# A change to a kernel

A Trainium2 kernel in raw Bass. Each change is traced through the code before it is run; then its result is given, and at the end why.

## The inputs

The reference program's inputs, by name, type and shape:

~~~text
x: float32 [4, 512, 512]
ctx_1024: float32 [4, 512, 256]
L0_xattn_in_proj_w: float32 [512, 256]
L0_xattn_conv_w: float32 [512, 4]
L0_xattn_conv_b: float32 [512]
L0_xattn_x_proj_w: float32 [48, 512]
L0_xattn_dt_proj_w: float32 [512, 16]
L0_xattn_dt_proj_b: float32 [512]
L0_xattn_A_log: float32 [512, 16]
L0_xattn_D: float32 [512]
L0_ffn_w1: float32 [2048, 512]
L0_ffn_w2: float32 [512, 2048]
L1_xattn_Wq: float32 [512, 2048]
L1_xattn_Wk: float32 [256, 2048]
L1_xattn_Wv: float32 [256, 2048]
L1_xattn_Wo: float32 [2048, 512]
L1_xattn_gq: float32 [128]
L1_xattn_gk: float32 [128]
L1_ffn_gate: float32 [8, 512]
L1_ffn_expert_bias: float32 [8]
L1_ffn_w1: float32 [8, 256, 512]
L1_ffn_w2: float32 [8, 512, 256]
L1_ffn_w3: float32 [8, 256, 512]
L1_ffn_shared_w1: float32 [256, 512]
L1_ffn_shared_w2: float32 [512, 256]
L1_ffn_shared_w3: float32 [256, 512]
~~~

## The kernel

This version passes the check below. Parts that the changes do not touch are left out, as marked.

~~~python
import concourse.bass as bass
from concourse import mybir
from contextlib import ExitStack
F32 = mybir.dt.float32
BF16 = mybir.dt.bfloat16
I32 = mybir.dt.int32
ALU = mybir.AluOpType
ACT = mybir.ActivationFunctionType
AX = mybir.AxisListType
RMAX = bass.bass_isa.ReduceOp.max
# ... lines 11 to 16 stand in the diff
DI, DS, DC, DR = 512, 16, 4, 16
EC = DI // P
HID = 2048
HG, HK = HID // 512, HID // P
H, D = 16, 128
GH = 2
NG = H // GH
GW = GH * D
# ... lines 25 to 29 left out
SCALE = float(D) ** -0.5
# ... lines 31 to 34 left out
assert NB >= (2 * B * L + E_ * (P - 1)) // P and NB % 4 == 0
REGION = B * L + P
RT = {"e": (0, E_), "j": (E_, NB), "q": (E_ + NB, B * L // P), "r": (E_ + NB + B * L // P, NB)}
RT_COLS = E_ + NB + B * L // P + NB
# ... lines 39 to 43 left out
RING = {"F1": "px", "F2": "px", "W": "px", "POST": "px", "TERN": "px",
        "A": "py", "CV": "py", "XQ": "py", "B": "py", "F2T": "py", "C": "py", "AP": "py"}
SEG_SIZE = {"A": 2, "XQ": 4, "F1": 4, "B": 2, "F2T": 4, "F2": 1, "C": 4, "AP": 4, "W": NG * (2 + GH), "POST": 4, "TERN": 5 * TC}
CV_PARTS = [(0, 3), (3, EC)]
# ... lines 48 to 63 left out
U_TURN = 2
G_FIRST = NG - U_TURN
U_FIRST = G_FIRST * (B - 1)
# ... lines 67 to 70 left out
def program(nc, t):
    ctx = ExitStack()
    with ctx:
        def sb(name, shape, dt=F32):
            return ctx.enter_context(nc.sbuf_tensor(name, shape, dt))
        def sem(name):
            return ctx.enter_context(nc.semaphore(name))
        bc_dram = nc.dram_tensor("bc_dram", (2 * DS, L), F32).ap()
        x3_dram = nc.dram_tensor("x3_dram", (B, L, DM), F32).ap()
        xg_dram = nc.dram_tensor("xg_dram", (E_ * REGION, DM), BF16).ap()
        og_dram = nc.dram_tensor("og_dram", (NB * P, DM), BF16).ap()
        kt_dram = nc.dram_tensor("kt_dram", (U_ALL, P, GH, L), F32).ap()
# ... lines 83 to 92 left out
        conv_w = sb("conv_w", [P, EC, DC])
        conv_b = sb("conv_b", [P, EC])
        dt_b = sb("dt_b", [P, EC])
        d_skip = sb("d_skip", [P, EC])
        a_neg = sb("a_neg", [P, EC, DS])
        xpT = sb("xpT", [P, EC, DR + 2 * DS])
        dtT = sb("dtT", [DR, DI])
        ipT = sb("ipT", [P, CC, DI])
# ... lines 101 to 111 left out
        xnT = sb("xnT", [P, NC, L])
        ctx_att = sb("ctx_att", [P, CC, L])
        SSM_W = 7 * EC * L
        arena = sb("arena", [P, SSM_W])
        def part(at, w):
            return arena[:, at:at + EC * w].rearrange("p (e w) -> p e w", e=EC)
        u = part(0, L)
        delta = part(EC * L, L)
        du = part(2 * EC * L, L)
# ... lines 121 to 128 stand in the diff
        xn = hbuf[:, 0].rearrange("p (t d) -> p t d", t=NT)
        pT = hbuf[:, :, :].rearrange("p h (k q) -> p h k q", k=NT)
        oT = sb("oT", [P, GH, L])
        ftmp = oT[:]
        v_ext = sb("v_ext", [P, NT, GH, D + 1])
        v_sb, v_ones = v_ext[:, :, :, 0:D], v_ext[:, :, :, D]
        v_flat = v_ext[:].rearrange("p t h w -> p (t h w)")[:, 0:NT * GW]
        xqT = v_flat.bitcast(BF16).rearrange("p (c q) -> p c q", c=NC)
        qk_raw = sb("qk_raw", [P, 2, NT, GW])
# ... lines 138 to 140 left out
        qkT = sb("qkT", [P, 2, GH, L])
# ... lines 142 to 144 left out
        dsum = sb("dsum", [P, 2, L])
# ... lines 146 to 156 left out
        bc_first = [bc, xnT[:].rearrange("p (i w) q -> p i w q", i=GH)]
        fsc = sb("fsc", [P, 2, 5, NT])
        wk = sb("wk", [P, CC, GW])
        wq = sb("wq", [P, NC, GW])
        wv = sb("wv", [P, CC, GW])
        wo = sb("wo", [P, GH, DM])
# ... lines 163 to 171 left out
        sz_first = hbuf[:, 0].rearrange("p (e q) -> p e q", e=EC)
# ... lines 173 to 177 left out
        arena_bf = arena[:, :].bitcast(BF16)
# ... lines 179 to 182 left out
        s_w1 = arena[:, at0:at0 + MW].rearrange("p (c m) -> p c m", c=NC)
        s_w3 = wq[:, :, :]
        s_w2 = wo[:, :, :]
        x3 = [xs[:], ws1[:].rearrange("p (t d) -> p t d", t=NT), bc[:].rearrange("p i w q -> p (i w) q"), xc[:]]
# ... lines 187 to 191 left out
        spare = [t[:].rearrange("p c w -> p (c w)") for t in (ctx_att, wk, wv)]
# ... lines 193 to 199 left out
        before = view(0, 640, "t e", t=B * NT + 1, e=E_)
# ... lines 201 to 233 left out
        px = [ctx.enter_context(nc.psum_tensor(f"px{i}", [P, 512], F32)) for i in range(2)]
        pp = [ctx.enter_context(nc.psum_tensor(f"pp{i}", [P, 512], F32)) for i in range(2)]
# ... lines 236 to 238 left out
        acc = [pp[0], pp[1], ps[0], ps[1]]
# ... lines 240 to 244 left out
        turned_scores = [hbuf[0:E_, 1, 1024 + i * L:1024 + (i + 1) * L] for i in range(2)]
# ... lines 246 to 263 left out
        px_full = [sem("px_full0"), sem("px_full1")]
# ... lines 265 to 269 left out
        bc_in = [sem("bc_in0"), sem("bc_in1")]
# ... lines 271 to 274 left out
        exp_done = [sem("exp_done0"), sem("exp_done1")]
        dbu_done = [sem("dbu_done0"), sem("dbu_done1")]
        scan_done = [sem("scan_done0"), sem("scan_done1")]
        hc_done = [sem("hc_done0"), sem("hc_done1")]
# ... lines 279 to 281 left out
        ln_step = sem("ln_step")
        ln_pow = sem("ln_pow")
        fq_step = sem("fq_step")
        gelu_done = sem("gelu_done")
        hq_step = sem("hq_step")
# ... lines 287 to 292 stand in the diff
        ps_full = [sem("ps_full0"), sem("ps_full1")]
        p_exp = sem("p_exp")
        sq_done = sem("sq_done")
        kt_in = sem("kt_in")
        k_stored = [sem("k_stored0"), sem("k_stored1")]
# ... lines 298 to 300 left out
        o2_full = [sem("o2_full0"), sem("o2_full1")]
# ... lines 302 to 345 left out
        rings = {"px": (px, px_full, px_drained), "py": (ps, py_full, py_drained)}
        def at(turn_, seg, j):
            halves, off = turn_
            banks, full, drained = rings[RING[seg[0]]]
            use = off[seg] + j
            return banks[use % 2][:], full[use % 2], drained[use % 2], halves[RING[seg[0]]] + use // 2 + 1
        def wait_drained(eng, turn_, seg, js):
            for j in js:
                _, _, drained, n = at(turn_, seg, j)
                eng.wait_ge(drained, n)
        def units_before(b):
            return b * U_TURN + U_FIRST
# ... lines 358 to 366 left out
        def w_at(turn_, g, k):
            halves, off = turn_
            assert off[("W", 0)] % 2 == 0 and k < 2
            return k, halves["px"] + off[("W", 0)] // 2 + g * W_HALF + 2
# ... lines 371 to 373 left out
        def unit_at(b, i):
            return units_before(b) + i, b * NG + (i if b == B - 1 else G_FIRST + i)
# ... lines 376 to 378 left out
        def bc_of(s, g, i):
            if s is FIRST_SCAN:
                j, odd = g
                return bc_first[odd][:, i], (bc_odd_in if odd else bc_in)[i], 16 * j + 16
            return bc[:, i], bc_in[i], 16 * ((s - 1) * NG + g) + 16 * (NG // 2) + 16
# ... lines 384 to 387 left out
        dram = t
        def first_unit(n):
            return n, n // G_FIRST * NG + n % G_FIRST
# ... lines 391 to 397 left out
        def is_first(g):
            return isinstance(g, int) and g == 0
        def is_last(g):
            return isinstance(g, int) and g == NG - 1
# ... lines 402 to 412 left out
        def _(sp):
            small = [(ident, dram["ident"]), (ident_bf, dram["ident_bf"]), (minus_bf, dram["minus_bf"]), (tri, dram["tri"]),
                     (conv_w, dram["conv_w"].rearrange("(e p) k -> p e k", p=P)),
                     (a_neg, dram["A_log"].rearrange("(e p) n -> p e n", p=P)),
                     (xpT, dram["xpT"].rearrange("(e p) k -> p e k", p=P)),
                     (dtT, dram["dtT"]), (earlier, dram["earlier"]), (rt, dram["rt"]),
                     (gateT, dram["gateT"].rearrange("(c p) e -> p c e", p=P)),
                     (conv_b, dram["conv_b"].rearrange("(e p) -> p e", p=P)),
                     (dt_b, dram["dt_b"].rearrange("(e p) -> p e", p=P)),
                     (d_skip, dram["D"].rearrange("(e p) -> p e", p=P)),
                     (gate_b, dram["gate_b"].rearrange("(o e) -> o e", o=1).broadcast_to((P, E_)))]
            def constants():
                for dst, src in small:
                    sp.dma_start(dst[:], src, allow_slow_non_contiguous=True).then_inc(const_in, 16)
                for i, name in enumerate(("gq", "gk")):
                    sp.dma_start(gains[:, i:i + 1], dram[name].rearrange("(p o) -> p o", o=1)).then_inc(const_in, 16)
            def bc_store(s, turn_):
# ... lines 430 to 436 stand in the diff
                    bc_load(bc[:, i], bc_in[i], i)
            def bc_load(dst, in_, n):
                src = bc_dram.rearrange("(w n) l -> n w l", w=2)[n].rearrange("(o w) l -> o w l", o=1)
                sp.dma_start(dst, src.broadcast_to((P, 2, L))).then_inc(in_, 16)
            def w_load(which, g):
                name, dst, s, chunk = {"k": ("Wk", wk, wk_in, CC), "q": ("Wq", wq, wq_in, NC), "v": ("Wv", wv, wv_in, CC)}[which]
                src = dram[name].rearrange("(c p) w -> p c w", p=P)
                sp.dma_start(dst[:], src[:, :, bass.ds(g * GW, GW)]).then_inc(s, 16)
            def ctx_load(b):
                sp.dma_start(ctx_att[:], dram["ctxT"][b].rearrange("(c p) l -> p c l", p=P)).then_inc(ctx_att_in, 16)
            def k_dma(n, G, groups, stage, g_next, ctx_next=None):
                bank, at_ = k_at(n, groups, "KT", 1)
                sp.wait_ge(pp_full[bank], at_)
                if g_next is not None:
                    w_load("k", g_next)
                if ctx_next is not None:
# ... lines 453 to 459 left out
            def wo_load(g):
                src = dram["Wo"].rearrange("(g h p) d -> g p h d", h=GH, p=P)
                sp.dma_start(wo[:], src[g]).then_inc(wo_in, 16)
            def w_stage(r, i, which):
                if which == 1:
                    src = dram["w1"].rearrange("(r t p) d -> r p t d", t=4, p=P)[r]
                else:
                    src = dram["w2"].rearrange("(r t p) d -> r p t d", t=1, p=P)[r - HG]
                sp.dma_start(stage[i].rearrange("p (t d) -> p t d", t=4 if which == 1 else 1), src).then_inc(stage_in[i], 16)
            sp.dma_start(ctx_ssm[:], dram["ctxT"][0].rearrange("(c p) l -> p c l", p=P)).then_inc(ctx_ssm_in, 16)
            sp.dma_start(ipT[:], dram["ipT"].rearrange("(c p) e -> p c e", p=P)).then_inc(ip_in, 16)
# ... lines 471 to 473 left out
            sp.dma_start(xs[:], dram["x"][0].rearrange("(t p) d -> p t d", p=P)).then_inc(x_in, 16)
# ... lines 475 to 481 left out
            for i in range(GH):
                bc_load(bc_first[1][:, i], bc_odd_in[i], GH + i)
            def first_dma(n):
                _, G = first_unit(n)
                ends = n % G_FIRST == G_FIRST - 1
                k_dma(n, G, 0, k_stage_first[n % 2], G_FIRST if n == U_FIRST - 1 else (n + 1) % G_FIRST,
# ... lines 488 to 490 left out
            for r in range(TC):
                for n in round_units(r):
                    first_dma(n)
                if r + 2 < TC:
                    for i in range(GH):
                        sp.wait_ge(hc_done[i], r + 2)
                        bc_load(bc_first[r % 2][:, i], (bc_odd_in if r % 2 else bc_in)[i], (r + 2) * GH + i)
# ... lines 498 to 504 left out
            wo_load(0)
            w_load("q", 0)
            def turn(b, off, scan):
                turn_ = turn_of(b, off)
# ... lines 509 to 515 stand in the diff
                for i in range(2):
                    sp.wait_ge(k_stored[i], 16 * (units_after(b) // 2))
                _, full, _, n = at(turn_, ("F2T", NT - 1), 3)
                sp.wait_ge(full, n)
                kt_load(b * NG)
# ... lines 521 to 526 stand in the diff
                    sp.wait_ge(pp_full[bank], n)
                    if nxt is not None:
                        w_load("q", nxt)
                    elif not scan:
                        sp.dma_start(s_w3, dram["s_w3T"].rearrange("(c p) m -> p c m", p=P)).then_inc(sw_in, 16)
                    sp.wait_ge(v_full[1], G + 1)
                    if nxt is not None:
                        w_load("v", nxt)
# ... lines 535 to 562 stand in the diff
                    sp.wait_ge(o2_added[i], b * NG + NG + 1)
                if scan:
                    wo_load(0)
                    sp.dma_start(x3_dram[b].rearrange("(t p) d -> p t d", p=P), xc[:]).then_inc(x3_stored, 16)
            for_batches(turn)
            sp.dma_start(s_w2, dram["s_w2T"].rearrange("(m p) d -> p m d", p=P)).then_inc(sw_in, 16)
            def row_values(ap):
                _, values = nc.values_load_multi_w_load_instructions(
                    ap, engines=[mybir.EngineType.SP], min_val=0, max_val=E_ * REGION - P,
                    skip_runtime_bounds_check_because="rows are worked out from counts of at most B * L tokens an expert")
# ... lines 573 to 602 left out
            for b in range(B):
                for k in range(NT):
                    sp.wait_ge(fin_step, NT * b + k + 1)
                    sp.dma_start(dram["out"][b].rearrange("(t p) d -> p t d", p=P)[:, k, :], x3[b][:, k]).then_inc(out_stored, 16)
            sp.wait_ge(out_stored, 16 * B * NT)
        @block.gpsimd
        def _(pool):
# ... lines 610 to 613 left out
            def diagonals(s):
                if s == 0:
                    pool.wait_ge(const_in, 16 * 17)
                else:
                    for i in range(GH):
                        pool.wait_ge(hc_done[i], s * NG + 1)
                taps = conv_w[:].rearrange("p e (k o) -> p (e k) o", o=1)
                nc.gpsimd.tensor_tensor(diag, ident[:].rearrange("p (o m) -> p o m", o=1).broadcast_to((P, EC * DC, P)),
                                        taps.broadcast_to((P, EC * DC, P)), ALU.mult).then_inc(diag_done, 1)
# ... lines 623 to 634 left out
            def key_rms(end, groups, cols):
# ... lines 636 to 638 left out
                dst, src = cols(rms_k), cols(ssv_k)
                half = minus_half[:, 0:1].rearrange("p (o n) -> p o n", o=1).broadcast_to(tuple(src.shape))
                nc.gpsimd.tensor_tensor(dst, src, half, ALU.pow).then_inc(rms_k_done, 1)
# ... lines 642 to 652 left out
            def turn(b, off, scan):
# ... lines 654 to 663 left out
                if not scan:
# ... lines 665 to 667 left out
                    nc.gpsimd.dma_start(s_w1, dram["s_w1T"].rearrange("(c p) m -> p c m", p=P)).then_inc(mw_in, 16)
                def expert_load(e):
                    for dst, name in ((m_up[:, :, :, 0], "m_w1T"), (m_up[:, :, :, 1], "m_w3T"), (m_w2, "m_w2T")):
                        src = dram[name].rearrange("e (c p) m -> e p c m", p=P)
                        nc.gpsimd.dma_start(dst[:, e], src[e]).then_inc(mw_in, 16)
                def group(g):
                    G = b * NG + g
                    row_rms(G)
                    if is_first(g):
# ... lines 677 to 710 left out
        def _(act):
            def scan_a(s, turn_, part_):
                for e in range(2 * part_, 2 * part_ + 2):
                    bank, full, drained, n = at(turn_, ("A", e // 2), e % 2)
                    act.wait_ge(full, n)
                    nc.scalar.activation(xin[:, e], bank, ACT.Copy).then_inc(drained, 1)
            def scan_silu(s, turn_, es):
                for e in es:
                    part_ = 0 if e < CV_PARTS[0][1] else 1
                    bank, full, drained, n = at(turn_, ("CV", part_), e - CV_PARTS[part_][0])
                    act.wait_ge(full, n)
                    nc.scalar.activation(u[:, e], bank, ACT.Silu, bias=conv_b[:, e:e + 1]).then_inc(drained, 1)
# ... lines 723 to 732 stand in the diff
                    act.wait_ge(full, n)
                    nc.scalar.activation(delta[:, e], bank, ACT.Identity, bias=dt_b[:, e:e + 1]).then_inc(drained, 1)
            def softplus_abs(turn_):
                wait_drained(act, turn_, ("C", 0), range(2, 4))
                nc.scalar.activation(hb[0], delta, ACT.Abs).then_inc(sp_act, 1)
            def softplus_exp(s):
                act.wait_ge(sp_act, 3 * s + 1)
                nc.scalar.activation(dA[0], hb[0], ACT.Exp, scale=-1.0).then_inc(sp_act, 1)
            def softplus_ln(s):
                act.wait_ge(bc_stored, 16 * s + 16)
                act.wait_ge(sp_act, 3 * s + 2)
                nc.scalar.activation(dA[1], dA[0], ACT.Ln, bias=ones[:, 0:1]).then_inc(sp_act, 1)
            def d_times_u(s):
                act.wait_ge(sp_step, 5 * s + 5)
                for e in range(EC):
                    nc.scalar.activation(u[:, e], u[:, e], ACT.Copy, scale=d_skip[:, e:e + 1]).then_inc(ud_done, 1)
            def decay(s, g, i):
                S = s * NG + g
                if is_first(g):
                    act.wait_ge(sp_step, 5 * s + 4)
                act.wait_ge(scan_done[i], 4 * S + 4)
                for e in range(EC):
                    nc.scalar.activation(dA[i][:, e], delta[:, e], ACT.Exp, scale=a_neg[:, e, bass.ds(g * GH + i, 1)]).then_inc(exp_done[i], 1)
            def gate_silu(s, call):
# ... lines 757 to 761 left out
                for e in range(EC):
                    nc.scalar.activation((dA[0] if s else sz_first)[:, e], xs[:, e], ACT.Silu, bias=ln_nm[:, 0, e:e + 1],
# ... lines 764 to 774 left out
            def w_out(j, i, which, qs):
                r = j * 2 + i
                if 0 in qs:
                    bank, n = tern_at(j, i, 0)
                    act.wait_ge(px_full[bank], n)
                    if which == 1:
                        nc.scalar.activation(ws1[:, bass.ds(r * 512, 512)], px[bank][:], ACT.Copy).then_inc(px_drained[bank], 1)
                    else:
                        nc.scalar.activation(ws2[:, bass.ds((r - HG) * P, P)], px[bank][:, 0:P], ACT.Copy).then_inc(px_drained[bank], 1)
                for q in qs:
                    bank, n = tern_at(j, i, q + 1)
                    act.wait_ge(px_full[bank], n)
                    if which == 1:
                        dst, src = w1t[:, q, bass.ds(r * 512, 512)], px[bank][:]
                    else:
                        dst = w2t[:, 4 * q:4 * q + 4, bass.ds((r - HG) * P, P)]
                        src = px[bank][:].rearrange("p (k d) -> p k d", k=4)
                    nc.scalar.activation(dst, src, ACT.Copy).then_inc(px_drained[bank], 1)
            def k_out(n, groups, stage, k_sq):
                for h in range(GH):
                    bank, at_ = k_at(n, groups, "KT", h)
                    act.wait_ge(pp_full[bank], at_)
                    nc.scalar.activation(k_sq[:, h], pp[bank][:], ACT.Square).then_inc(k_squares, 1)
# ... lines 798 to 801 left out
                    nc.scalar.activation(stage[:, h], pp[bank][:], ACT.Copy, scale=kgain[:, 0:1]).then_inc(pp_drained[bank], 1)
            def k_sums_out(n, G, groups, h):
# ... lines 804 to 807 left out
                nc.scalar.activation(ssv_k[:, bass.ds(G * (GH * NT) + h * NT, NT)], pp[bank][:, 0:NT], ACT.Identity, bias=eps[:, 0:1],
                                     scale=1.0 / D).then_inc(pp_drained[bank], 1)
# ... lines 810 to 813 left out
            def ctx_load(s):
                act.dma_start(ctx_ssm[:], dram["ctxT"][s].rearrange("(c p) l -> p c l", p=P)).then_inc(ctx_ssm_in, 16)
# ... lines 816 to 866 left out
            for i in range(GH):
                act.wait_ge(hc_done[i], TC + 1)
            k_out(unit_at(0, 0)[0], 0, k_stage_turn[0], k_sq_turn)
            k_sums_out(*unit_at(0, 0), 0, 0)
            def turn(b, off, scan):
                turn_ = turn_of(b, off)
                def rounded(seg, j, dst):
                    bank, full, drained, n = at(turn_, seg, j)
                    act.wait_ge(full, n)
                    nc.scalar.activation(dst, bank.rearrange("p (c q) -> p c q", c=4), ACT.Identity, bias=minus_magic[:, 0:1]).then_inc(drained, 1)
# ... lines 877 to 944 left out
                def xn_out():
                    for i in range(2):
                        act.wait_ge(k_stored[i], units_after(b) // 2 * 16)
                    for k in range(NT):
                        bank, full, drained, n = at(turn_, ("AP", 0), k)
                        act.wait_ge(full, n)
                        nc.scalar.activation(xnT[:, :, k * P:(k + 1) * P], bank.rearrange("p (c q) -> p c q", c=NC), ACT.Copy).then_inc(drained, 1)
                def group(g):
                    G = b * NG + g
                    def v_rows_out():
                        for j in range(2):
                            act.wait_ge(v_full[j], G + 1)
                            nc.scalar.activation(v_sb[:, 2 * j:2 * j + 2], ps[j][:].rearrange("p (t h d) -> p t h d", t=2, h=GH),
                                                 ACT.Copy).then_inc(v_out[j], 1)
# ... lines 959 to 966 left out
                    def mean_squares(j):
                        act.wait_ge(sq_done, G * (NT * GH) + (j + 1) * (2 * GH))
                        nc.scalar.activation(ssv[:, j], ss[:, j], ACT.Identity, bias=eps[:, 0:1], scale=1.0 / D).then_inc(ssv_done, 1)
                    def q_out(j):
                        act.wait_ge(rms_done, G * 2 + j + 1)
                        bank, _ = pp_at(G, units_after(b), "Q", j)
                        for h in range(GH):
                            for i in range(2):
                                k = 2 * j + i
                                m = nc.scalar.activation(qraw[:, k, h * D:(h + 1) * D], pp[bank][:, i * GW + h * D:i * GW + (h + 1) * D],
                                                         ACT.Copy, scale=rms[:, j, h, i:i + 1])
# ... lines 978 to 981 left out
                    def qT_out(h):
                        bank, n = pp_at(G, units_after(b), "QT", h)
                        act.wait_ge(pp_full[bank], n)
                        nc.scalar.activation(qT[:, h], pp[bank][:], ACT.Copy).then_inc(pp_drained[bank], 1)
# ... lines 986 to 991 left out
                    def o_scale(G, g, h):
                        act.wait_ge(rden_done, 2 * (G * GH + h) + 2)
                        bank, _ = d_at(turn_, g, h)
                        for k in range(NT - 1):
                            nc.scalar.activation(o_rows[:, h, k], o_bank[h][:, k * (D + 1):k * (D + 1) + D], ACT.Copy,
                                                 scale=rden[:, h, k:k + 1]).then_inc(o_scaled, 1)
                        nc.scalar.activation(o_rows[:, h, NT - 1], px[bank][:, 0:D], ACT.Copy, scale=rden[:, h, NT - 1:NT]).then_inc(px_drained[bank], 1)
                    def o_out(G, h):
                        act.wait_ge(o_turned, G * GH + h + 1)
                        nc.scalar.activation(oT[:, h], o_bank[h][:], ACT.Copy).then_inc(o_copied, 1)
# ... lines 1002 to 1004 left out
                    if is_first(g):
# ... lines 1006 to 1013 left out
                    else:
                        o_out(G - 1, 0)
                        o_scale(G - 1, g - 1, 1)
# ... lines 1017 to 1026 left out
                    for h in range(GH):
                        qT_out(h)
                    if is_first(g):
                        act.wait_ge(rms_k_done, b + 3)
                    exps(0)
# ... lines 1032 to 1040 stand in the diff
                        o_out(G, 1)
                for_groups(act, group)
                if scan:
                    if b + 2 < B:
                        ctx_load(b + 2)
# ... lines 1046 to 1049 left out
            def xt_out(b, k):
                act.wait_ge(xt_full, b * NT + k + 1)
                nc.scalar.activation(xnT_moe[b][:, :, k * P:(k + 1) * P], xt_bank[k % 2][:].rearrange("p (c q) -> p c q", c=NC),
                                     ACT.Copy).then_inc(xt_drained, 1)
# ... lines 1054 to 1058 left out
            def scores_out(b):
# ... lines 1060 to 1062 left out
                nc.scalar.activation(gl[:, b % 2, 0].rearrange("p t e -> p (t e)"), pp[b % 2][:, 0:NT * E_], ACT.Copy).then_inc(scored, 1)
            def routed_out(b, ss=range(2)):
# ... lines 1065 to 1067 left out
                for s in ss:
                    for k in range(NT):
                        nc.scalar.activation(routed[b % 2][:, s, k], xn_moe[b][:, k], ACT.Copy,
# ... lines 1071 to 1101 left out
            def block_out(j, slot, q, turns, head):
# ... lines 1103 to 1105 left out
                nc.scalar.activation(oblk[q], pp[slot][:], ACT.Copy).then_inc(bo_out, 1)
# ... lines 1107 to 1123 left out
        def _(dve):
            for s, n in ((px_full[0], HALF_START["px"]), (px_full[1], HALF_START["px"]), (px_drained[0], HALF_START["px"]),
# ... lines 1126 to 1137 left out
            V.tensor_scalar(shift[:], gains[:, 3:4], -float(D) ** 0.5, SAFE, ALU.mult, ALU.add).then_inc(gain_step, 1)
            dve.wait_ge(gain_step, 4)
            V.tensor_scalar(shift[:], shift[:], 0.0, None, ALU.min).then_inc(gain_step, 1)
            def ternary(j, i, which):
# ... lines 1142 to 1145 left out
                dve.wait_ge(px_full[bank], n)
# ... lines 1147 to 1156 left out
            def softplus_start(s):
                dve.wait_ge(sp_act, 3 * s + 2)
                V.tensor_scalar(hb[1], dA[0], 1.0, 1.0, ALU.add, ALU.subtract).then_inc(sp_step, 1)
            def softplus_end(s):
                dve.wait_ge(sp_step, 5 * s + 1)
                V.tensor_tensor(hb[0], hb[1], dA[0], ALU.subtract).then_inc(sp_step, 1)
                dve.wait_ge(sp_act, 3 * s + 3)
                dve.wait_ge(sp_step, 5 * s + 2)
                V.tensor_tensor(dA[1], dA[1], hb[0], ALU.subtract).then_inc(sp_step, 1)
                dve.wait_ge(sp_step, 5 * s + 3)
                V.scalar_tensor_tensor(delta, delta, 0.0, dA[1], ALU.max, ALU.add).then_inc(sp_step, 1)
# ... lines 1168 to 1170 left out
            def times_b(s, g, i):
# ... lines 1172 to 1175 left out
                if s is FIRST_SCAN and i == 0:
                    dve.wait_ge(hc_done[i], g + 1)
                else:
                    dve.wait_ge(y_added, s * DS + g * GH + i + 1)
                V.tensor_tensor(hb[i], du, bc_i[:, 0:1, :].broadcast_to((P, EC, L)), ALU.mult).then_inc(dbu_done[i], 1)
            def scans(s, g, i, es=range(EC)):
                S = s * NG + g
                for e in es:
                    if e == 0:
                        dve.wait_ge(dbu_done[i], S + 1)
                    dve.wait_ge(exp_done[i], 4 * S + e + 1)
                    V.tensor_tensor_scan(hb[i][:, e], dA[i][:, e], hb[i][:, e], 0.0, ALU.mult, ALU.add).then_inc(scan_done[i], 1)
            def times_c(s, g, i):
                bc_i, _, _ = bc_of(s, g, i)
                dst = hb[i]
                if s is FIRST_SCAN:
                    g = g[0] * 2 + g[1]
                    dst = hc_first[i]
                    if i == 0:
                        dve.wait_ge(y_added, g * GH + 1)
                dve.wait_ge(scan_done[i], 4 * (s * NG + g) + 8)
                V.tensor_tensor(dst, hb[i], bc_i[:, 1:2, :].broadcast_to((P, EC, L)), ALU.mult).then_inc(hc_done[i], 1)
            def add_y(s, g, i):
                if is_first(g) and i == 0:
                    dve.wait_ge(ud_done, EC * s + EC)
                dve.wait_ge(hc_done[i], s * NG + g + 2)
                dve.wait_ge(y_added, s * DS + g * GH + i + 2)
                V.tensor_tensor(u, u, hb[i], ALU.add).then_inc(y_added, 1)
# ... lines 1204 to 1221 left out
            def normalized(kind, src, done, dst=xn):
                for k in range(NT):
                    V.tensor_scalar(dst[:, k], src[:, k], ln_r[:, kind, k:k + 1], ln_nm[:, kind, k:k + 1], ALU.mult, ALU.add).then_inc(done, 1)
# ... lines 1225 to 1241 left out
            def gate_y(s):
                dve.wait_ge(sz_done, 4 * s + 4)
                dve.wait_ge(y_added, DS * s + DS + 2)
                for e in range(EC):
                    y = y_first[e][:] if s is FIRST_SCAN else u[:, e]
                    V.tensor_tensor(u[:, e], y, (dA[0] if s else sz_first)[:, e], ALU.mult).then_inc(yz_done, 1)
            def scan_end(turn_):
                for k in range(NT):
                    bank, full, drained, n = at(turn_, ("POST", 0), k)
                    dve.wait_ge(full, n)
                    V.tensor_tensor(xs[:, k], xs[:, k], bank, ALU.add).then_inc(drained, 1)
# ... lines 1253 to 1271 left out
            def turn(b, off, scan):
# ... lines 1273 to 1293 left out
                def hidden_out(k):
                    if k >= 2:
                        dve.wait_ge(hq_step, 24 * b + 6 * (k - 2) + 6)
                    for j in range(HG):
                        bank, full, drained, n = at(turn_, ("F1", k), j)
                        dve.wait_ge(full, n)
                        V.scalar_tensor_tensor(hbuf[:, k % 2, j * 512:(j + 1) * 512], bank, fsc[:, 0, 4, k:k + 1],
                                               ws1[:, j * 512:(j + 1) * 512], ALU.mult, ALU.mult).then_inc(drained, 1)
# ... lines 1302 to 1310 left out
                def ffn_out(k):
                    bank, full, drained, n = at(turn_, ("F2", k), 0)
# ... lines 1313 to 1315 left out
                    V.scalar_tensor_tensor(ftmp[:, k % 2], bank, fsc[:, 1, 4, k:k + 1], ws2[:], ALU.mult, ALU.mult).then_inc(drained, 1)
                    dve.wait_ge(drained, n)
# ... lines 1318 to 1348 left out
                def add_out(g, k):
                    if k < 2:
                        bank, n = w_at(turn_, g, k)
                        dve.wait_ge(px_full[bank], n)
                        V.tensor_tensor(xc[:, k], xc[:, k], px[bank][:], ALU.add).then_inc(px_drained[bank], 1)
                    else:
                        dve.wait_ge(o2_full[k % 2], b * NG + g + 1)
                        V.tensor_tensor(xc[:, k], xc[:, k], ps[k % 2][:], ALU.add).then_inc(o2_added[k % 2], 1)
                def recip(g, h):
                    bank, n = d_at(turn_, g, h)
                    dve.wait_ge(o_full, (b * NG + g) * GH + h + 1)
                    at = (NT - 1) * (D + 1)
                    V.reciprocal(rden[:, h, 0:NT - 1], o_bank[h][:, 0:at].rearrange("p (t w) -> p t w", w=D + 1)[:, :, D]).then_inc(rden_done, 1)
                    dve.wait_ge(px_full[bank], n)
                    V.reciprocal(rden[:, h, NT - 1:NT], px[bank][:, D:D + 1]).then_inc(rden_done, 1)
                def group(g):
                    if is_first(g):
# ... lines 1366 to 1370 left out
                            scans(b + 1, g, 1)
                        else:
                            moe_norm(0)
                            moe_norm(1)
# ... lines 1375 to 1399 stand in the diff
                            add_out(g, k)
                for_groups(dve, group)
            for_batches(turn)
            def cols(name):
                at, n = RT[name]
                return rt[:, at:at + n]
            def over(ap, n):
                return ap.rearrange("p (o e) -> p o e", o=1).broadcast_to((P, n, ap.shape[-1]))
            def across(ap, n):
                return ap.rearrange("p (e o) -> p e o", o=1).broadcast_to((P, ap.shape[-1], n))
# ... lines 1410 to 1578 left out
        def _(pe):
            def mm(out, lhsT, rhs, first, last, **kw):
                return nc.tensor.matmul(out, lhsT, rhs, start=first, stop=last, **kw)
            def use(turn_, seg, j):
                bank, full, drained, n = at(turn_, seg, j)
                if not (isinstance(n, int) and n == 1):
                    pe.wait_ge(drained, n - 1)
                return bank, full
            def scan_a(s, turn_, part_):
                pe.wait_ge(ctx_ssm_in, 16 * s + 16)
                if s > 0:
                    pe.wait_ge(yz_done, EC * s)
                for e in range(2 * part_, 2 * part_ + 2):
                    bank, full = use(turn_, ("A", part_), e % 2)
                    for c in range(CC):
                        m = mm(bank, ipT[:, c, e * P:(e + 1) * P], ctx_ssm[:, c], c == 0, c == CC - 1)
                    m.then_inc(full, 1)
            def scan_conv(s, turn_, es):
                pe.wait_ge(diag_done, s + 1)
                for e in es:
                    part_ = 0 if e < CV_PARTS[0][1] else 1
                    bank, full = use(turn_, ("CV", part_), e - CV_PARTS[part_][0])
                    for back in range(DC):
                        m = mm(bank[:, back:L], diag[:, e * DC + DC - 1 - back], xin[:, e, 0:L - back], back == 0, back == DC - 1,
                               skip_group_check=True)
                    m.then_inc(full, 1)
# ... lines 1605 to 1617 stand in the diff
            def scan_end(s, turn_):
                pe.wait_ge(yz_done, EC * s + EC)
                for k in range(NT):
                    bank, full = use(turn_, ("POST", 0), k)
                    for e in range(EC):
# ... lines 1623 to 1625 left out
            def y_sum(g, i):
                pe.wait_ge(hc_done[i], g + 2)
                for e in range(EC):
                    m = mm(y_first[e][:], ident[:], hc_first[i][:, e], False, True, skip_group_check=True)
                m.then_inc(y_added, 1)
            def w_turned(j, i, which, qs):
# ... lines 1632 to 1634 left out
                for q in qs:
                    bank, n = tern_at(j, i, q + 1)
                    pe.wait_ge(px_drained[bank], n - 1)
                    for k in range(4):
                        at = k * DM + q * P if which == 1 else (4 * q + k) * P
                        out = px[bank][:, k * P:(k + 1) * P]
                        mm(out, w_plus[i][:, at:at + P], ident_bf[:], True, False)
                        m = mm(out, w_minus[i][:, at:at + P], minus_bf[:], False, True)
                    m.then_inc(px_full[bank], 1)
            def w_scale_turned(j, i, which):
                r = j * 2 + i
                bank, n = tern_at(j, i, 0)
                pe.wait_ge(px_drained[bank], n - 1)
                pe.wait_ge(scale_done, r + 1)
                for k in range(4 if which == 1 else 1):
                    m = nc.tensor.transpose(px[bank][:, k * P:(k + 1) * P], w_scale[:, i, k:k + 1].broadcast_to((P, P)), ident[:])
                m.then_inc(px_full[bank], 1)
# ... lines 1652 to 1662 stand in the diff
                pe.wait_ge(pp_drained[bank], at_)
                pe.wait_ge(k_squares, n * GH + h + 1)
                for k in range(NT):
                    m = mm(pp[bank][:, k:k + 1], k_sq[:, h, k * P:(k + 1) * P], ones[:, 0:1], True, True)
                m.then_inc(pp_full[bank], 1)
# ... lines 1668 to 1670 left out
            scan_conv(0, before_turns, range(EC))
# ... lines 1672 to 1675 left out
            def first_k(n, h):
                k_turned(n, 0, n // G_FIRST + 1, h)
# ... lines 1678 to 1687 left out
            pe.wait_ge(ud_done, EC)
            for e in range(EC):
                mm(y_first[e][:], ident[:], u[:, e], True, True)
# ... lines 1691 to 1721 left out
            def turn(b, off, scan):
# ... lines 1723 to 1845 left out
                def out_proj(g, k, hs=range(GH)):
                    G = b * NG + g
                    pe.wait_ge(wo_in, 16 * G + 16)
                    pe.wait_ge(o_copied, G * GH + hs[-1] + 1)
                    if k < 2:
                        bank, n = w_at(turn_, g, k)
                        pe.wait_ge(px_drained[bank], n - 1)
                        out, full = px[bank], px_full[bank]
                    else:
                        out, full = ps[k % 2], o2_full[k % 2]
                    for h in hs:
                        m = mm(out[:], oT[:, h, k * P:(k + 1) * P], wo[:, h], h == 0, h == GH - 1, skip_group_check=True)
                    if GH - 1 in hs:
                        m.then_inc(full, 1)
# ... lines 1860 to 1866 left out
                def group(g):
                    G = b * NG + g
                    def q_rows(j):
                        pe.wait_ge(wq_in, 16 * G + 16)
                        bank = pp_use(G, "Q", j)
                        for i in range(2):
                            k = 2 * j + i
                            for c in range(NC):
                                m = mm(pp[bank][:, i * GW:(i + 1) * GW], xnT[:, c, k * P:(k + 1) * P], wq[:, c], c == 0, c == NC - 1)
                        m.then_inc(pp_full[bank], 1)
                    def v_rows(j):
                        pe.wait_ge(ctx_att_in, b * 16 + 16 * B)
                        pe.wait_ge(wv_in, G * 16 + 16)
                        for i in range(2):
                            k = 2 * j + i
                            for c in range(CC):
                                m = mm(ps[j][:, i * GW:(i + 1) * GW], ctx_att[:, c, k * P:(k + 1) * P], wv[:, c], c == 0, c == CC - 1)
                        m.then_inc(v_full[j], 1)
                    def q_turned(h):
                        pe.wait_ge(q_scaled, G * (NT * GH - 2) + NT + 1 + h)
                        bank = pp_use(G, "QT", h)
                        for k in range(NT):
                            m = nc.tensor.transpose(pp[bank][:, k * P:(k + 1) * P], qraw[:, k, h * D:(h + 1) * D], ident[:])
                        m.then_inc(pp_full[bank], 1)
                    def scores(h, k):
# ... lines 1892 to 1900 left out
                        mm(ps[use % 2][:], kT[:, h, k * P:(k + 1) * P], qT[:, h], True, True).then_inc(ps_full[use % 2], 1)
                    def values(h, k):
# ... lines 1903 to 1909 left out
                        for j in range(NT):
                            out = o_bank[h][:, j * (D + 1):(j + 1) * (D + 1)] if j < NT - 1 else px[bank][:, 0:D + 1]
                            m = mm(out, pT[:, h, k, j * P:(j + 1) * P], v_ext[:, k, h], k == 0 and j in (0, NT - 1), k == NT - 1, skip_group_check=True)
                            if k == NT - 1 and j == NT - 2:
                                m.then_inc(o_full, 1)
                        if k == NT - 1:
                            m.then_inc(px_full[bank], 1)
                    if is_first(g):
# ... lines 1918 to 1925 left out
                    else:
                        q_rows(0)
                        turned(g - 1, 1)
                        q_rows(1)
# ... lines 1930 to 1941 stand in the diff
                    scores(0, 2)
                    scores(0, 3)
                    values(0, 0)
                    scores(1, 0)
# ... lines 1946 to 1955 left out
                for k in range(NT):
                    out_proj(NG - 1, k, range(1))
                turned(NG - 1, 1)
                for k in range(NT):
                    out_proj(NG - 1, k, range(1, GH))
# ... lines 1961 to 1979 left out
            def logits(b):
                pe.wait_ge(xt_drained, NT * b + NT)
                for c in range(NC):
                    m = mm(pd[0:E_, :], gateT[:, c], xnT_moe[b][:, c], c == 0, c == NC - 1)
                m.then_inc(logits_full, 1)
            def scores_turned(b):
# ... lines 1986 to 1988 left out
                for k in range(NT):
                    m = nc.tensor.transpose(pp[b % 2][:, k * E_:(k + 1) * E_], turned_scores[b % 2][:, k * P:(k + 1) * P], ident[0:E_, 0:E_])
                m.then_inc(sig_turned, 1)
            def places(b):
# ... lines 1993 to 1997 left out
                mm(out, earlier[:], chosen[:].rearrange(flat), True, False)
                mm(out, ones[:], before[:, NT * b:NT * b + NT].rearrange(flat), False, True).then_inc(place_full, 1)
            def up(X, m_):
# ... lines 2001 to 2003 left out
                for c in range(NC):
                    m = mm(px[0][:], s_w1[:, c, m_ * P:(m_ + 1) * P], xnT_moe[X][:, c], c == 0, c == NC - 1)
# ... lines 2006 to 2051 left out
            mm(acc[3][:, 0:E_], ones[:], before[:, B * NT], True, True).then_inc(count_full, 1)
# ... lines 2053 to 2166 left out
~~~

## The check

Each version is built for the chip and then run in the instruction-level simulator with its race detector on. The run must end, and the outputs must be finite and agree with the reference within bounds. A version can fail by a data race, a semaphore race, a deadlock, NaN or inf, wrong values, a read of memory that it has not written, or a refusal by the build. The simulator fills memory that was never written with NaN and refuses most reads of bytes that still belong to an earlier tile.

## Change 1, to the kernel above

~~~diff
--- before.py
+++ after.py
@@ -11,6 +11,7 @@
 P = 128
 B, L, DM = 4, 512, 512
 NT = L // P
+LH = L // 2
 NC = DM // P
 CD = 256
 CC = CD // P
@@ -121,8 +122,9 @@
         dA = [part(3 * EC * L, L), part(4 * EC * L, L)]
         hb = [part(5 * EC * L, L), part(6 * EC * L, L)]
         xin = dA[0]
-        bcs = dA[1][0:2 * DS, 0]
-        dlo = dA[1][0:DR, 1]
+        xbc = dA[1][0:DR + 2 * DS, 0]
+        dlo, bcs = xbc[0:DR], xbc[DR:DR + 2 * DS]
+        wk_last = arena[:, EC * L:EC * L + CC * (NG - 1) * GW].rearrange("p (c w) -> p c w", c=CC)
         bc = sb("bc", [P, GH, 2, L])
         diag = bc[:].rearrange("p i w q -> p (i w q)").rearrange("p (n m) -> p n m", m=P)
         hbuf = sb("hbuf", [P, 2, HID])
@@ -287,6 +289,7 @@
         f_tmp = sem("f_tmp")
         x2_done = sem("x2_done")
         apn = sem("apn")
+        wk_last_in = sem("wk_last_in")
         wk_in, wq_in, wv_in, wo_in = sem("wk_in"), sem("wq_in"), sem("wv_in"), sem("wo_in")
         pp_full = [sem("pp_full0"), sem("pp_full1")]
         pp_drained = [sem("pp_drained0"), sem("pp_drained1")]
@@ -430,7 +433,7 @@
                 if s > 0:
                     for i in range(GH):
                         sp.wait_ge(hc_done[i], s * NG + 1)
-                wait_drained(sp, turn_, ("B", 0), [0])
+                wait_drained(sp, turn_, ("B", 0), range(2))
                 sp.dma_start(bc_dram, bcs[:]).then_inc(bc_stored, 16)
                 sp.wait_ge(bc_stored, 16 * s + 16)
                 for i in range(GH):
@@ -509,7 +512,7 @@
                 count = U_TURN if scan else NG
                 for i in range(count):
                     n, G = unit_at(b, i)
-                    g_next = (G_FIRST + 1 if i == 0 else 0 if b == B - 2 else G_FIRST) if scan else i + 1 if i + 1 < count else None
+                    g_next = (G_FIRST + 1 if i == 0 else 0 if b == B - 2 else G_FIRST) if scan else None
                     k_dma(n, G, b * NG, k_stage_turn[i % 2], g_next)
                 if scan:
                     bc_store(b + 1, turn_)
@@ -521,6 +524,10 @@
                 if scan:
                     sp.wait_ge(x2_done, NT * b + NT)
                     sp.dma_start(xs[:], dram["x"][b + 1].rearrange("(t p) d -> p t d", p=P)).then_inc(x_in, 16)
+                def next_bc(g):
+                    for i in range(GH):
+                        sp.wait_ge(hc_done[i], (b + 1) * NG + g + 2)
+                        bc_load(bc[:, i], bc_in[i], g * GH + GH + i)
                 def group(g, nxt):
                     G = b * NG + g
                     bank, n = pp_at(G, units_after(b), "Q", 1)
@@ -535,28 +542,27 @@
                     if not is_first(g):
                         sp.wait_ge(o2_full[1], G)
                         wo_load(g)
+                    if scan and nxt is not None and not (isinstance(g, int) and g == NG - 1):
+                        next_bc(g)
                     if not (isinstance(g, int) and g == NG - 1):
                         sp.wait_ge(ps_full[1], (G + 1) * (GH * NT // 2))
                         kt_load(G + 1)
                     elif scan:
                         ctx_load(b + 1)
-                def next_bc(g):
-                    for i in range(GH):
-                        sp.wait_ge(hc_done[i], (b + 1) * NG + g + 2)
-                        bc_load(bc[:, i], bc_in[i], g * GH + GH + i)
                 if not scan:
                     sp.wait_ge(x2_done, NT * B)
                     sp.wait_ge(x3_stored, 16 * B)
                     for i in range(B - 1):
                         sp.dma_start(x3[i], x3_dram[i].rearrange("(t p) d -> p t d", p=P)).then_inc(x3_in[i], 16)
                 group(0, 1)
-                if scan:
-                    next_bc(0)
                 with sp.Fori(1, NG - 1) as g:
                     group(g, g + 1)
-                    if scan:
-                        next_bc(g)
                 group(NG - 1, 0 if scan else None)
+                if b == B - 2:
+                    for i in range(GH):
+                        sp.wait_ge(exp_done[i], 4 * B * NG)
+                        sp.wait_ge(dbu_done[i], B * NG)
+                    sp.dma_start(wk_last, dram["Wk"].rearrange("(c p) w -> p c w", p=P)[:, :, GW:NG * GW]).then_inc(wk_last_in, 16)
                 for i in range(2):
                     bank, n = w_at(turn_, NG - 1, i)
                     sp.wait_ge(px_drained[bank], n)
@@ -723,10 +729,10 @@
             def scan_b(s, turn_):
                 if s > 0:
                     act.wait_ge(bc_stored, 16 * s)
-                for i, dst in enumerate((bcs, dlo)):
+                for i in range(2):
                     bank, full, drained, n = at(turn_, ("B", 0), i)
                     act.wait_ge(full, n)
-                    nc.scalar.activation(dst[:], bank[0:dst.shape[0], :], ACT.Copy).then_inc(drained, 1)
+                    nc.scalar.activation(xbc[:, i * LH:(i + 1) * LH], bank[0:DR + 2 * DS, 0:LH], ACT.Copy).then_inc(drained, 1)
             def scan_c(s, turn_):
                 for e in range(EC):
                     bank, full, drained, n = at(turn_, ("C", 0), e)
@@ -1032,9 +1038,9 @@
                     if is_first(g):
                         decays(1)
                     exps(1)
+                    o_scale(G, g, 0)
                     if is_first(g) and scan:
                         d_times_u(b + 1)
-                    o_scale(G, g, 0)
                     if is_last(g):
                         o_out(G, 0)
                         o_scale(G, g, 1)
@@ -1375,25 +1381,31 @@
                             dve.wait_ge(x3_in[2], 16)
                             layernorm(3, 2 + 3 * B, x3[2])
                     else:
-                        recip(g - 1, 1)
                         if scan:
                             times_b(b + 1, g, 0)
                             times_b(b + 1, g, 1)
                             scans(b + 1, g, 0)
                             scans(b + 1, g, 1, range(0, 2))
-                        add_out(g - 1, 0)
-                        add_out(g - 1, 1)
+                        for k in (0, 2, 3):
+                            add_out(g - 1, k)
                         if scan:
                             scans(b + 1, g, 1, range(2, EC))
-                        add_out(g - 1, 2)
-                        add_out(g - 1, 3)
-                    if scan:
+                        add_out(g - 1, 1)
+                    if scan and is_first(g):
+                        times_c(b + 1, g, 0)
+                        recip(g, 0)
+                        times_c(b + 1, g, 1)
+                        recip(g, 1)
                         for i in range(GH):
-                            times_c(b + 1, g, i)
                             add_y(b + 1, g, i)
-                    recip(g, 0)
+                    else:
+                        if scan:
+                            for i in range(GH):
+                                times_c(b + 1, g, i)
+                                add_y(b + 1, g, i)
+                        for h in range(GH):
+                            recip(g, h)
                     if is_last(g):
-                        recip(g, 1)
                         if scan:
                             gate_y(b + 1)
                         for k in range(NT):
@@ -1605,13 +1617,13 @@
             def scan_b(s, turn_):
                 wait_drained(pe, turn_, ("CV", 0), [2])
                 wait_drained(pe, turn_, ("CV", 1), [0])
-                for j, (a, z) in enumerate(((DR, DR + 2 * DS), (0, DR))):
+                for j in range(2):
                     bank, full = use(turn_, ("B", 0), j)
                     for e in range(EC):
-                        m = mm(bank[0:z - a, :], xpT[:, e, a:z], u[:, e], e == 0, e == EC - 1)
+                        m = mm(bank[0:DR + 2 * DS, 0:LH], xpT[:, e], u[:, e, j * LH:(j + 1) * LH], e == 0, e == EC - 1)
                     m.then_inc(full, 1)
             def scan_c(s, turn_):
-                wait_drained(pe, turn_, ("B", 0), [1])
+                wait_drained(pe, turn_, ("B", 0), range(2))
                 for e in range(EC):
                     bank, full = use(turn_, ("C", 0), e)
                     mm(bank, dtT[:, e * P:(e + 1) * P], dlo[:], True, True).then_inc(full, 1)
@@ -1652,11 +1664,17 @@
                 pe.wait_ge(signs_done, 8 * r + 8 if which == 1 else 8 * HG + 2 * (r - HG) + 2)
             def k_turned(n, groups, loads, h):
                 pe.wait_ge(ctx_att_in, loads * 16)
-                pe.wait_ge(wk_in, n * 16 + 16)
+                late = n - units_before(B - 1) - 1
+                if late < 0:
+                    pe.wait_ge(wk_in, n * 16 + 16)
+                    w = wk[:, :, :]
+                else:
+                    pe.wait_ge(wk_last_in, 16)
+                    w = wk_last[:, :, late * GW:(late + 1) * GW]
                 bank, at_ = k_at(n, groups, "KT", h)
                 pe.wait_ge(pp_drained[bank], at_)
                 for c in range(CC):
-                    m = mm(pp[bank][:], wk[:, c, h * D:(h + 1) * D], ctx_att[:, c], c == 0, c == CC - 1)
+                    m = mm(pp[bank][:], w[:, c, h * D:(h + 1) * D], ctx_att[:, c], c == 0, c == CC - 1)
                 m.then_inc(pp_full[bank], 1)
             def k_sums(n, groups, k_sq, h):
                 bank, at_ = k_at(n, groups, "SS", h)
@@ -1930,12 +1948,12 @@
                         v_rows(0)
                         v_rows(1)
                         out_proj(g - 1, 0)
-                        out_proj(g - 1, 1)
                         for j in range(2):
                             pe.wait_ge(v_out[j], G + 1)
                         out_proj(g - 1, 2)
+                        out_proj(g - 1, 3)
                         q_turned(0)
-                        out_proj(g - 1, 3)
+                        out_proj(g - 1, 1)
                     q_turned(1)
                     scores(0, 0)
                     scores(0, 1)
~~~

### Trace

1. The hunks, in order.
- `LH = 256`.
- `xbc = dA[1][0:48, 0]` replaces separate `bcs`/`dlo`. `wk_last` is a view of arena columns 2048 to 5632.
- New semaphore `wk_last_in`.
- SP `bc_store` waits on both B drains.
- SP `k_dma` in the last turn passes `g_next = None`.
- SP `next_bc` moves into `group`, between `wo_load(g)` and `kt_load(G + 1)`. A `wk_last` DMA is added after the groups of turn B-2.
- ACT `scan_b` drains two half-width banks into `xbc`.
- ACT `o_scale(G, g, 0)` goes before `d_times_u`.
- DVE: `add_out` order becomes 0, 2, 3, 1; both `recip` calls move into the same group; the first group interleaves `times_c` and `recip`.
- PE `scan_b` and `scan_c` work on halves and wait on both drains.
- PE `k_turned` picks `wk` or `wk_last`.
- PE `out_proj` order becomes 0, 2, 3, `q_turned(0)`, 1, touching `px`, `ps`, `oT`, `wo`.

2. Does the B segment still compute the same bytes? PE writes `bank[0:48, 0:256]` from `xpT[:, e]` (48 columns) and `u[:, e, j*256:(j+1)*256]`. ACT copies that to `xbc[:, i*256:(i+1)*256]`. Rows 0 to 15 are `dlo`, rows 16 to 47 `bcs`, matching the old column ranges `(0, DR)` and `(DR, DR + 2 * DS)`. ACT and PE operands start at partition 0; only the DMA reads from partition 16. Every reader needs both halves, and both SP and PE wait on `range(2)`. `softplus_ln` overwrites `dA[1]` only after `bc_stored` 16s+16, and its `sp_act` chain follows the C drains, which follow the `dlo` reads. Closed.

3. `wk_last` size and index: CC*(NG-1)*GW = 2*7*256 = 3584 columns, from 2048 to 5632, inside `delta` (2048 to 4096) and `du` (4096 to 6144). `units_before(3)` = 6 + 18 = 24. Unit 24 gives `late` = -1 and uses `wk`, whose group 0 was loaded by `g_next` = 0 in turn 2. Unit 25 gives `late` = 0, Wk columns 256 to 512, group 1. Unit 31 gives `late` = 6, group 7. The DMA source `GW:NG*GW` has 1792 columns, matching 7*256. Indices are right.

4. Is the `wk_last` write ordered after the readers of `delta` and `du`? The last decay is S = 31 and brings `exp_done[i]` to 4*31+4 = 128 = 4*B*NG. The last `times_b` brings `dbu_done[i]` to 32 = B*NG. SP waits for both. Later tenants of the arena (`s_w1`, the expert weights) sit at offsets in left-out lines, as do the Pool waits before them; that stays open. The x3 loads follow all the `k_dma` waits on `pp_full`.

5. Can `next_bc(g)` before `kt_load(G + 1)` deadlock? It waits for `hc_done[i]` at (b+1)*NG+g+2, from `times_c` of group g on DVE. Before it DVE needs `add_out(g-1, 0..3)`, hence PE's `out_proj(g-1, ...)`, whose `wo` for g-1 was loaded one group earlier. Nothing there needs K of G+1. `wo_load(g)` is issued before `next_bc`. No cycle.

6. DVE and ACT in the first group: `add_y` needs `ud_done`, given by `d_times_u`, now after `o_scale(G, g, 0)`, which needs `rden_done` 2*(G*GH)+2. DVE issues `recip(g, 0)` before either `add_y`, so this closes. In other groups `recip(g, 0)` then `recip(g, 1)` keeps the `rden_done` count order.

7. Reordered `out_proj`: k = 0 and 1 use `px`, k = 2 and 3 use `ps[0]` and `ps[1]`. The `v_out` waits stand before k = 2, so V rows are drained before the banks are reused. DVE drains 0, 2, 3, 1, the order PE makes them. Banks are consistent.

8. All four `out_proj` calls also read `wo[:, h]`. Who overwrites `wo`, and behind which wait? SP in `group(g)`:
`sp.wait_ge(o2_full[1], G)`
`wo_load(g)`
`o2_full[1]` is raised by `out_proj(g-1, 3)`, through `out, full = ps[k % 2], o2_full[k % 2]` and `m.then_inc(full, 1)`. Before the change k = 3 was the last call of group g-1, so its completion covered the other three. The Trainium skill's TensorE page says matmuls start and complete in program order, which makes that reasoning sound for earlier matmuls only.

9. By hand for g = 1, b = 0, G = 1. PE: `out_proj(0, 0)`, the `v_out` waits, `out_proj(0, 2)`, `out_proj(0, 3)` raising `o2_full[1]` to 1, `q_turned(0)` with a wait on `q_scaled`, then `out_proj(0, 1)` with a wait on `px_drained[bank]`, reading `wo[:, 0]` and `wo[:, 1]`. SP: `pp_full` of Q 1 and `v_full[1]` at 2 come from matmuls earlier still; then `o2_full[1]` at 1 passes and the DMA writes Wo group 1 into all of `wo`. No increment after `out_proj(0, 1)` is waited on by SP before that DMA.

10. Could another wait order them? The SP lines from the Q wait to `wo_load` are printed: `pp_full`, `v_full[1]`, `o2_full[1]`. None follows k = 1. `out_proj(0, 1)` waits on `wo_in` at 16*0+16, a lower bound that the new load does not block. `wo` is one buffer, `[P, GH, DM]`. So the DMA write and the PE read of `wo` are unordered, in every group 1 to 7 of every turn. The remaining `out_proj(NG - 1, k, ...)` calls after the loop still run k up to 3 last, so only the in-loop order is affected.

11. Does `oT` suffer likewise? `o_out(G, 0)` on ACT waits on `o_turned`, raised by PE turns of group G. `out_proj(g-1, 1)` is issued before the scores of G, so those turns come later in PE order. That one closes.

12. Weighing: the `wo` overwrite at g = 1 of turn 0 has no ordering at all and is met on any schedule by a detector that follows semaphores; if the load landed early the values would be wrong too, but the detector speaks first. The arena tenancy of step 4 is only an open point and arises later. The forecast is a data race on `wo` between SP's `wo_load(g)` and PE's `out_proj(g - 1, 1)`.

Verdict before the run: it fails with a data race (chance of passing: 4 in 100).

### Result

The version failed with a data race.

~~~text
RaceCondition: Single-core race (core 0)
WRITE(wo) without proper synchronization with prior op READ(wo) which is PE instruction #1011, but this WRITE is only synchronized with PE instructions through #1006. The current op is SDMA packets on HWDGE queue of SP (qSPDynamicHW) engines 0,1,2,3,4,5,6,7,8,9,10,11,12,13,14,15 (#105 on engine 0).
Prior Instruction I-7852 :  PE Matmult wait:S[px_drained1]>=R[PE_tmp_7787] out=[dt.float32@px1_set:[[512, 128], [1, 512]]] in=[dt.float32@wo_set:[[1024, 128], [1, 512]], dt.float32@oT_set+128:[[1024, 128], [1, 128]]] start_tensor_calc=True stop_tensor_calc=False tile_size=(128, 128) tile_position=(0, 0) 
Current Instruction I-276 :  SP DMACopy out=[dt.float32@wo_set:[[1024, 128], [512, 2], [1, 512]], R64[SP_bcreg0_lo:SP_bcreg0_hi]] in=[dt.float32@in_Wo_set:R[SP_tmp_274][[512, 128], [65536, 2], [1, 512]], R64[SP_bcreg0_lo:SP_bcreg0_hi]] queue=qSPDynamicHW mode=Copy oob_is_err=True cce_op=AluOpType.bypass single_packet=False ant_dge_precooked=True  update:S[wo_in]+=16
~~~

## Trying a fix

Steps 8 to 10 found this. PE #1011, I-7852, reads `wo` for px1 from `oT_set+128`: `out_proj(g - 1, 1)`. SP's I-276 is `wo_load(g)`, ordered only through PE #1006. SP must also wait for that call's `px_full` count; the new PE order stays.

~~~diff
--- before.py
+++ after.py
@@ -542,4 +542,6 @@
                     if not is_first(g):
                         sp.wait_ge(o2_full[1], G)
+                        bank, n = w_at(turn_, g - 1, 1)
+                        sp.wait_ge(px_full[bank], n)
                         wo_load(g)
                     if scan and nxt is not None and not (isinstance(g, int) and g == NG - 1):
~~~

The last matmul of `out_proj(g - 1, 1)` raises `px_full[1]` to the awaited count, so every read of `wo` precedes the load. `px_full` is raised in PE order. A deadlock is unlikely: before that call PE needs nothing that SP issues later in the group, since K of G and both weights were requested earlier. The arena tenancy of step 4 could still hide a second fault. Chance of passing: 86 in 100.

The patched version passed the check.

The pass confirms that the added wait orders the `wo` load and that no deadlock follows; the patched version was not run on a chip. This cures the fault. The deadlock argument leaned on left-out lines, such as those that raise `q_scaled`; the run bears out its conclusion. The kept `o2_full[1]` wait is now redundant, since k = 3 ends before k = 1. The load can no longer start during `q_turned(0)` or k = 1; of the two, only k = 1 reads `wo`. The new PE order stays.

## Why change 1 failed

The deciding rule: a wait on one matmul's completion covers the matmuls before it and none issued after it. It comes from the Trainium skill's TensorE page (matmuls end in program order). Before the change k = 3 came last, so `o2_full[1]` covered all four readers. A chip would be exposed too: nothing there holds the DMA back until k = 1 has read `wo`, and weights of group g could enter group g-1's product; not run.

The trace in hindsight. Steps 8 to 10 decided it, and they hold: they named the buffer, both accesses and the wait that no longer covers the read. Step 1 has one false line, which did not bear on the forecast: of the two PE functions it names, only `scan_b` works on halves, and only `scan_c` waits on both B drains. Step 4 left the Pool tenants of the arena open because their lines are left out; the repair does not touch them, and the pass of the patched version shows no such fault under this check. It likewise shows none in what steps 5 to 7 closed. Step 11 argues from `o_turned`, whose PE lines are left out, so its order is likely, not shown.

To carry over. When matmul groups that read a reloaded buffer are reordered, check that the loader waits for something that comes only after the group now issued last has ended, such as that group's own semaphore or the drain of its bank; a wait on an earlier group covers only that group and the matmuls before it.
